# A change to a kernel

A Trainium2 kernel in Tile for eight cores. Each change is traced through the code before it is run; then its result is given, and at the end why.

## The inputs

From the reference program:

~~~python
kernel_name = 'mk_prb_d1_jaxref_r8_febe3a'
~~~

The reference program's inputs, by name, type and shape, before any split over the cores:

~~~text
L0_attn_x: bfloat16 [1, 1024, 256]
L0_attn_wq: bfloat16 [256, 256]
L0_attn_wk: bfloat16 [256, 256]
L0_attn_wv: bfloat16 [256, 256]
L0_attn_wo: bfloat16 [256, 256]
L0_ffn_gate_weight: bfloat16 [64, 256]
L0_ffn_w_gate: bfloat16 [64, 256, 96]
L0_ffn_w_up: bfloat16 [64, 256, 96]
L0_ffn_w_down: bfloat16 [64, 96, 256]
~~~

## The kernel

This version passes the check below. Lines that stand in the diff are not repeated here, as marked.

~~~python
import numpy as np
import ml_dtypes
import concourse.bass as bass
from concourse import mybir
BF = mybir.dt.bfloat16
F32 = mybir.dt.float32
ACT = mybir.ActivationFunctionType
ALU = mybir.AluOpType
AX = mybir.AxisListType
PE = mybir.EngineType.PE
CORES = ("core_a", "core_b", "hbm")
# ... lines 12 to 17 stand in the diff
        "L0_attn_wo": (None, CORES),
        "L0_ffn_w_gate": (CORES, None, None),
        "L0_ffn_w_up": (CORES, None, None),
        "L0_ffn_w_down": (CORES, None, None),
    }
def _tables():
# ... lines 24 to 36 stand in the diff
        g, r = divmod(c, 32)
        if r < 16:
            row = (g % 2) * 16 + r
            selq[row, c] = 1.0
# ... lines 41 to 51 stand in the diff
    sin = np.repeat(np.sin(ang), 2, axis=1).T
    cos = np.repeat(np.cos(ang), 2, axis=1).T
    cs = np.concatenate([cos] * 4 + [sin] * 4, axis=0)
# ... lines 55 to 80 stand in the diff
        wo = cp.tile([128, 2, 32], BF, name="wo")
# ... lines 82 to 349 stand in the diff
~~~

## The check

Each version is built for the chip and then run in the instruction-level simulator with its race detector on. The run must end, and the outputs must be finite and agree with the reference within bounds. A version can fail by a data race, a semaphore race, a deadlock, NaN or inf, wrong values, a read of memory that it has not written, or a refusal by the build. The simulator fills memory that was never written with NaN and refuses most reads of bytes that still belong to an earlier tile. Tile gives a tile its slot at its first write; tiles of one tag take their slots in the order in which the code first writes them, while other ready work may be reordered; a deadlock over slots is found when the kernel is built.

## Change 1, to the kernel above

~~~diff
--- before.py
+++ after.py
@@ -12,6 +12,7 @@
 GROUP = [list(range(8))]
 def input_shard_spec():
     return {
+        "L0_attn_x": (None, CORES, None),
         "L0_attn_wq": (CORES, None),
         "L0_attn_wk": (CORES, None),
         "L0_attn_wv": (CORES, None),
@@ -24,13 +25,13 @@
     ident = np.eye(128, dtype=np.float32)
     proj = np.zeros((128, 160), np.float32)
     for r in range(32):
-        proj[r, r] = 0.25
-        proj[32 + r, 32 + r] = 1.0
+        proj[r, r] = 0.5
+        proj[32 + r, 32 + r] = 0.5
         proj[64 + r, 128 + r] = 1.0
         src = r ^ 1
         sign = -1.0 if r % 2 == 0 else 1.0
-        proj[src, 64 + r] = 0.25 * sign
-        proj[32 + src, 96 + r] = sign
+        proj[src, 64 + r] = 0.5 * sign
+        proj[32 + src, 96 + r] = 0.5 * sign
     selq = np.zeros((128, 128), np.float32)
     selk = np.zeros((128, 128), np.float32)
     for c in range(128):
@@ -41,11 +42,7 @@
             selq[64 + row, c] = 1.0
             selk[32 + row, c] = 1.0
             selk[96 + row, c] = 1.0
-    onehot = np.zeros((128, 256), np.float32)
-    for g in range(2):
-        for r in range(128):
-            onehot[4 * g + r // 32, g * 128 + r] = 1.0
-    consts = np.concatenate([ident, proj, selq, selk, onehot], axis=1)
+    consts = np.concatenate([ident, proj, selq, selk], axis=1)
     pos = np.arange(1024, dtype=np.float32)[:, None]
     inv = (10000.0 ** (-(np.arange(0, 16, 2, dtype=np.float32) / 16))).astype(np.float32)
     ang = (pos * inv).astype(np.float32)
@@ -55,26 +52,29 @@
     return consts.astype(ml_dtypes.bfloat16), cs.astype(ml_dtypes.bfloat16)
 def kernel(tc, ins, outs):
     nc = tc.nc
-    out = outs[0]
+    with tc.manual_schedule():
+        _kernel(tc, nc, ins, outs[0])
+def _kernel(tc, nc, ins, out):
     x = ins["L0_attn_x"]
     gate = ins["L0_ffn_gate_weight"]
     consts_np, cs_np = _tables()
     consts_d = nc.inline_tensor(consts_np, name="consts_tab")
     cs_d = nc.inline_tensor(cs_np, name="rope_tab")
-    xt = x[0, :, :].rearrange("(t p) d -> p t d", p=128)
-    pid = nc.sync.partition_id()
     with (
         tc.sbuf_pool(name="const", bufs=1) as cp,
         tc.sbuf_pool(name="work", bufs=1) as wp,
-        tc.sbuf_pool(name="exps", bufs=12) as ep,
-        tc.sbuf_pool(name="ffn", bufs=4) as fp,
-        tc.psum_pool(name="acc", bufs=1) as accp,
-        tc.psum_pool(name="gu", bufs=4) as gup,
-        tc.psum_pool(name="misc", bufs=2) as mp,
+        tc.sbuf_pool(name="exps", bufs=4) as ep,
+        tc.sbuf_pool(name="ffn", bufs=3) as fp,
+        tc.psum_pool(name="big", bufs=2) as bigp,
+        tc.psum_pool(name="gu", bufs=3) as gup,
+        tc.psum_pool(name="misc", bufs=1) as mp,
     ):
-        xs = cp.tile([128, 8, 256], BF, name="xs")
+        def ps_tile(shape, dt=F32):
+            return gup.tile(shape, dt, name="gu")
+        def ms_tile(shape, dt=F32):
+            return mp.tile(shape, dt, name="ms")
         xo = cp.tile([128, 256], BF, name="xo")
-        cst = cp.tile([128, 800], BF, name="cst")
+        cst = cp.tile([128, 544], BF, name="cst")
         cs = cp.tile([128, 1024], BF, name="cs")
         wqkv = cp.tile([96, 256], BF, name="wqkv")
         gw = cp.tile([64, 256], BF, name="gw")
@@ -82,268 +82,308 @@
         wg = cp.tile([128, 8, 2, 96], BF, name="wg")
         wu = cp.tile([128, 8, 2, 96], BF, name="wu")
         wd = cp.tile([128, 2, 3, 256], BF, name="wd")
+        wgp = cp.tile([128, 2, 2, 3, 4, 32], BF, name="wgp")
+        wup = cp.tile([128, 2, 2, 3, 4, 32], BF, name="wup")
+        mhalf = cp.tile([128, 1], F32, name="mhalf")
+        va = cp.tile([128, 8, 2, 17], BF, name="va")
+        warm = cp.tile([128, 512], BF, name="warm")
+        nc.sync.dma_start(out=xo[:], in_=x[0, :, :])
         nc.scalar.dma_start(out=cst[:], in_=consts_d[:, :])
-        for c in range(4):
-            nc.sync.dma_start(out=xs[:, 2 * c:2 * c + 2, :], in_=xt[:, 2 * c:2 * c + 2, :])
-        nc.sync.dma_start(out=xo[:], in_=x[0, bass.ds(pid * 128, 128), :])
+        nc.sync.dma_start(out=wg[:], in_=ins["L0_ffn_w_gate"][:, :, :].rearrange("e (p k) i -> p e k i", k=2))
         nc.scalar.dma_start(out=wqkv[0:32, :], in_=ins["L0_attn_wq"][:, :])
         nc.scalar.dma_start(out=wqkv[32:64, :], in_=ins["L0_attn_wk"][:, :])
+        nc.sync.dma_start(out=wu[:], in_=ins["L0_ffn_w_up"][:, :, :].rearrange("e (p k) i -> p e k i", k=2))
         nc.scalar.dma_start(out=wqkv[64:96, :], in_=ins["L0_attn_wv"][:, :])
-        nc.gpsimd.dma_start(out=gw[:], in_=gate[:, :])
-        nc.gpsimd.dma_start(out=cs[:], in_=cs_d[:, :])
-        nc.gpsimd.dma_start(out=wo[:], in_=ins["L0_attn_wo"][:, :].rearrange("(a p) f -> p a f", p=128))
-        nc.sync.dma_start(out=wg[:], in_=ins["L0_ffn_w_gate"][:, :, :].rearrange("e (p k) i -> p e k i", k=2))
-        nc.sync.dma_start(out=wu[:], in_=ins["L0_ffn_w_up"][:, :, :].rearrange("e (p k) i -> p e k i", k=2))
+        nc.scalar.dma_start(out=gw[:], in_=gate[:, :])
+        nc.sync.dma_start(out=cs[:], in_=cs_d[:, :])
+        nc.sync.dma_start(out=wo[:], in_=ins["L0_attn_wo"][:, :].rearrange("(a p) f -> p a f", p=128))
         nc.sync.dma_start(
             out=wd[:],
-            in_=ins["L0_ffn_w_down"][:, :, :].rearrange("(g e) (i j) h -> (e i) g j h", g=2, j=3),
-        )
+            in_=ins["L0_ffn_w_down"][:, :, :].rearrange("(g e) (i j) h -> (e i) g j h", g=2, j=3))
         ident = cst[:, 0:128]
         projm = cst[0:96, 128:288]
         selq = cst[:, 288:416]
         selk = cst[:, 416:544]
-        onehot = cst[0:8, 544:800].rearrange("p (g r) -> p g r", g=2)
-        wgp = cp.tile([128, 2, 2, 3, 4, 32], BF, name="wgp")
-        wup = cp.tile([128, 2, 2, 3, 4, 32], BF, name="wup")
-        mhalf = cp.tile([128, 8], F32, name="mhalf")
+        nc.vector.memset(warm[:], 0.0)
         nc.gpsimd.memset(mhalf[:], -0.5)
+        nc.gpsimd.memset(va[:, :, :, 16], 1.0)
+        tiny = wp.tile([128, 1], F32, name="tiny")
+        nc.scalar.activation(out=tiny[:], in_=warm[:, 0:1], func=ACT.Exp)
+        def keep_warm(n, cols=512):
+            for _ in range(n):
+                pw = ms_tile([128, 512])
+                nc.tensor.matmul(pw[:, 0:cols], lhsT=warm[:, 0:128], rhs=warm[:, 0:cols], start=True, stop=True)
+        st = wp.tile([128, 6], F32, name="st")
+        mv = wp.tile([128, 2], F32, name="mv")
+        ve = wp.tile([128, 1], F32, name="ve")
+        rs = wp.tile([128, 1], F32, name="rs")
+        nc.vector.bn_stats(out=st[:], in_=xo[:])
+        nc.vector.bn_aggr(out=mv[:], in_=st[:])
+        nc.vector.tensor_scalar(out=ve[:], in0=mv[:, 1:2], scalar1=1e-5, scalar2=None, op0=ALU.add)
+        nc.gpsimd.tensor_tensor(out=rs[:], in0=ve[:], in1=mhalf[:], op=ALU.pow)
+        xof = wp.tile([128, 256], F32, name="xof")
+        xohl = wp.tile([128, 2, 256], BF, name="xohl")
+        nc.vector.tensor_scalar(out=xohl[:, 0, :], in0=xo[:], scalar1=mv[:, 0:1], scalar2=rs[:, 0:1],
+                                op0=ALU.subtract, op1=ALU.mult)
+        nc.vector.tensor_scalar(out=xof[:], in0=xo[:], scalar1=mv[:, 0:1], scalar2=rs[:, 0:1],
+                                op0=ALU.subtract, op1=ALU.mult)
+        xoT = wp.tile([128, 2, 2, 128], BF, name="xoT")
+        px = ps_tile([128, 2, 128], BF)
+        for k in range(2):
+            nc.tensor.transpose(px[:, k, :], xohl[:, 0, k::2], ident)
+        nc.vector.tensor_copy(out=xoT[:, 0, :, :], in_=px[:])
+        nc.vector.tensor_tensor(out=xohl[:, 1, :], in0=xof[:], in1=xohl[:, 0, :], op=ALU.subtract)
+        xnA = cp.tile([128, 8, 256], BF, name="xnA")
+        xs = cp.tile([128, 8, 256], BF, name="xs")
+        with tc.collective(replica_groups=GROUP, shared_outs=[xnA[:], xs[:]], sems=2, stream="x") as cc:
+            inc = cc.remote_dma_broadcast_einops(
+                xnA[:], xoT[:, 0, :, :].rearrange("p k t -> p (k t)"), remote_sem=cc.sems[0],
+                repeat="R p f -> S p R f")
+            cc.wait_inc(cc.sems[0], inc, acquire=[xnA[:]])
+            inc = cc.remote_dma_broadcast_einops(xs[:], xo[:], remote_sem=cc.sems[1], repeat="R p f -> S p R f")
+            cc.wait_inc(cc.sems[1], inc, acquire=[xs[:]])
         for g in range(2):
             for src, dst in ((wg, wgp), (wu, wup)):
                 for k in range(2):
                     nc.gpsimd.tensor_copy(
                         out=dst[:, g, k, :, :, :],
                         in_=src[:, 4 * g:4 * g + 4, k, :].rearrange("p e (i j) -> p j e i", j=3))
-        def stats(src, mv):
-            st = wp.tile([128, 6], F32, name="st", bufs=4)
-            nc.vector.bn_stats(out=st[:], in_=src)
-            nc.vector.bn_aggr(out=mv, in_=st[:])
-        def rstd_of(mv, n, name):
-            ve = wp.tile([128, n], F32, name=name + "v")
-            rs = wp.tile([128, n], F32, name=name)
-            nc.vector.tensor_scalar(out=ve[:], in0=mv, scalar1=1e-5, scalar2=None, op0=ALU.add)
-            nc.gpsimd.tensor_tensor(out=rs[:], in0=ve[:], in1=mhalf[:, 0:n], op=ALU.pow)
-            return rs
-        xn = cp.tile([128, 8, 256], BF, name="xn")
-        mv = cp.tile([128, 8, 2], F32, name="mv")
-        for c in range(4):
-            for t in (2 * c, 2 * c + 1):
-                stats(xs[:, t, :], mv[:, t, :])
-            rs = rstd_of(mv[:, 2 * c:2 * c + 2, 1], 2, f"rs{c}")
-            for i, t in enumerate((2 * c, 2 * c + 1)):
-                nc.vector.tensor_scalar(
-                    out=xn[:, t, :], in0=xs[:, t, :], scalar1=mv[:, t, 0:1], scalar2=rs[:, i:i + 1],
-                    op0=ALU.subtract, op1=ALU.mult)
-        mvo = wp.tile([128, 2], F32, name="mvo")
-        stats(xo[:], mvo[:])
-        rso = rstd_of(mvo[:, 1:2], 1, "rso")
-        xof = wp.tile([128, 256], F32, name="xof")
-        xohl = wp.tile([128, 2, 256], BF, name="xohl")
-        nc.vector.tensor_scalar(out=xof[:], in0=xo[:], scalar1=mvo[:, 0:1], scalar2=rso[:, 0:1],
-                                op0=ALU.subtract, op1=ALU.mult)
-        nc.vector.tensor_copy(out=xohl[:, 0, :], in_=xof[:])
-        nc.vector.tensor_tensor(out=xohl[:, 1, :], in0=xof[:], in1=xohl[:, 0, :], op=ALU.subtract)
-        with tc.manual_schedule(engines={PE}):
-            wprj = cp.tile([128, 2, 160], BF, name="wprj")
-            pw = mp.tile([128, 2, 160], F32, name="pm")
+        gwT = cp.tile([128, 2, 64], BF, name="gwT")
+        pg = ps_tile([128, 2, 64], BF)
+        for k in range(2):
+            nc.tensor.transpose(pg[:, k, :], gw[:, k::2], ident[0:64, 0:64])
+        nc.scalar.copy(out=gwT[:], in_=pg[:])
+        wprj = cp.tile([128, 2, 160], BF, name="wprj")
+        pw = ps_tile([128, 2, 160])
+        for k in range(2):
+            nc.tensor.matmul(pw[:, k, :], lhsT=wqkv[:, k::2], rhs=projm, start=(k == 0), stop=True,
+                             skip_group_check=True)
+        nc.scalar.copy(out=wprj[:], in_=pw[:])
+        px = ps_tile([128, 2, 128], BF)
+        for k in range(2):
+            nc.tensor.transpose(px[:, k, :], xohl[:, 1, k::2], ident)
+        nc.scalar.copy(out=xoT[:, 1, :, :], in_=px[:])
+        pl = ps_tile([128, 64])
+        for n, (a, k) in enumerate(((0, 0), (0, 1), (1, 0), (1, 1))):
+            nc.tensor.matmul(pl[:], lhsT=xoT[:, a, k, :], rhs=gwT[:, k, :], start=(n == 0), stop=(n == 3))
+        lg = wp.tile([128, 64], F32, name="lg")
+        nc.vector.tensor_copy(out=lg[:], in_=pl[:])
+        m8 = wp.tile([128, 8], F32, name="m8")
+        nc.vector.max(out=m8[:], in_=lg[:])
+        rest = wp.tile([128, 64], F32, name="rest")
+        negm = wp.tile([128, 1], F32, name="negm")
+        nc.vector.tensor_scalar(out=negm[:], in0=m8[:, 0:1], scalar1=-1.0, scalar2=None, op0=ALU.mult)
+        nc.vector.match_replace(out=rest[:], in_to_replace=m8[:], in_values=lg[:], imm_value=-3e38)
+        ea = wp.tile([128, 64], F32, name="ea")
+        er = wp.tile([128, 64], F32, name="er")
+        nc.scalar.activation(out=ea[:], in_=lg[:], func=ACT.Exp, bias=negm[:, 0:1])
+        nc.scalar.activation(out=er[:], in_=rest[:], func=ACT.Exp, bias=negm[:, 0:1])
+        es = wp.tile([128, 64], F32, name="es")
+        den = wp.tile([128, 1], F32, name="den")
+        nc.vector.tensor_tensor(out=es[:], in0=ea[:], in1=er[:], op=ALU.subtract)
+        nc.vector.tensor_reduce(out=den[:], in_=es[:], axis=AX.X, op=ALU.add)
+        rden = wp.tile([128, 1], F32, name="rden")
+        nc.vector.reciprocal(out=rden[:], in_=den[:])
+        wt = wp.tile([128, 64], BF, name="wt")
+        nc.vector.tensor_scalar(out=wt[:], in0=es[:], scalar1=rden[:, 0:1], scalar2=0.5, op0=ALU.mult, op1=ALU.mult)
+        pt = ps_tile([64, 128], BF)
+        nc.tensor.transpose(pt[:], wt[:], ident)
+        wT = cp.tile([64, 128], BF, name="wT")
+        nc.vector.tensor_copy(out=wT[:], in_=pt[:])
+        wown = nc.dram_tensor("wown", [8, 8, 128], BF)
+        with tc.collective(replica_groups=GROUP, shared_outs=[wown[:, :, :]], sems=1, stream="w") as cc:
+            inc = cc.remote_dma_broadcast_einops(wown[:, :, :], wT[:], remote_sem=cc.sems[0],
+                                                 rearrange="R (S e) p -> S e R p")
+            cc.wait_inc(cc.sems[0], inc, acquire=[wown[:, :, :]])
+        wB = cp.tile([128, 2, 1024], BF, name="wB")
+        wf = wown[:, :, :].rearrange("e r p -> e (r p)")
+        for g in range(2):
+            nc.sync.dma_start(out=wB[:, g, :],
+                              in_=wf[4 * g:4 * g + 4, :].unsqueeze(1).broadcast_to([4, 32, 1024]))
+        wo4 = wp.tile([128, 2, 4, 32], BF, name="wo4")
+        nc.vector.tensor_copy(out=wo4[:], in_=wo[:].unsqueeze(2).broadcast_to([128, 2, 4, 32]))
+        woT = cp.tile([128, 2, 128], BF, name="woT")
+        pwo = ps_tile([128, 2, 128], BF)
+        for a in range(2):
+            nc.tensor.transpose(pwo[:, a, :], wo4[:, a, :, :].rearrange("p g f -> p (g f)"), ident)
+        nc.scalar.copy(out=woT[:], in_=pwo[:])
+        qT = cp.tile([128, 1024], BF, name="qT")
+        kT = cp.tile([128, 1024], BF, name="kT")
+        bqk = cp.tile([128, 1024], BF, name="bqk")
+        def xn_of(k, hf):
+            return xnA[:, 4 * hf:4 * hf + 4, 128 * k:128 * k + 128]
+        def qk_raw(hf):
+            lo = 512 * hf
+            pq = ps_tile([128, 4, 128])
             for k in range(2):
-                nc.tensor.matmul(pw[:, k, :], lhsT=wqkv[:, k::2], rhs=projm, start=(k == 0), stop=True,
-                                 skip_group_check=True)
-            nc.scalar.copy(out=wprj[:], in_=pw[:])
-            gwT = cp.tile([128, 2, 64], BF, name="gwT")
-            woT = cp.tile([32, 2, 128], BF, name="woT")
-            pg = mp.tile([128, 2, 64], BF, name="pm")
-            for k in range(2):
-                nc.tensor.transpose(pg[:, k, :], gw[:, k::2], ident[0:64, 0:64])
-            nc.scalar.copy(out=gwT[:], in_=pg[:])
-            pwo = mp.tile([32, 2, 128], BF, name="pm")
-            for k in range(2):
-                nc.tensor.transpose(pwo[:, k, :], wo[:, k, :], ident)
-            nc.scalar.copy(out=woT[:], in_=pwo[:])
-            xnT = cp.tile([128, 2, 1024], BF, name="xnT")
-            qT = cp.tile([128, 1024], BF, name="qT")
-            kT = cp.tile([128, 1024], BF, name="kT")
-            bqk = cp.tile([128, 1024], BF, name="bqk")
-            va = cp.tile([128, 8, 2, 17], BF, name="va")
-            nc.gpsimd.memset(va[:, :, :, 16], 1.0)
-            def project(hf):
-                lo = 512 * hf
+                nc.tensor.matmul(pq[:], lhsT=wprj[:, k, 0:128], rhs=xn_of(k, hf), start=(k == 0), stop=(k == 1))
+            nc.vector.tensor_tensor(out=bqk[:, lo:lo + 512], in0=pq[:].rearrange("p a b -> p (a b)"),
+                                    in1=cs[:, lo:lo + 512], op=ALU.mult)
+        def values_proj(hf):
+            pv = ms_tile([128, 4, 32])
+            for i in range(4):
                 for k in range(2):
-                    px = mp.tile([128, 512], BF, name="pm")
-                    for i in range(4):
-                        nc.tensor.transpose(px[:, 128 * i:128 * i + 128], xn[:, 4 * hf + i, k::2], ident)
-                    nc.any.tensor_copy(out=xnT[:, k, lo:lo + 512], in_=px[:])
-                pq = mp.tile([128, 512], F32, name="pm")
+                    nc.tensor.matmul(pv[:, i, :], lhsT=xnA[:, 4 * hf + i, 128 * k:128 * k + 128],
+                                     rhs=wprj[:, k, 128:160], start=(i == 0 and k == 0), stop=(k == 1),
+                                     skip_group_check=True)
+            nc.vector.tensor_copy(out=va[:, 4 * hf:4 * hf + 4, :, 0:16],
+                                  in_=pv[:].rearrange("p t (h d) -> p t h d", h=2))
+        def rope(hf):
+            lo = 512 * hf
+            pk = ps_tile([128, 512])
+            nc.tensor.matmul(pk[:], lhsT=selk, rhs=bqk[:, lo:lo + 512], start=True, stop=True)
+            nc.vector.tensor_copy(out=kT[:, lo:lo + 512], in_=pk[:])
+            pq = ps_tile([128, 512])
+            nc.tensor.matmul(pq[:], lhsT=selq, rhs=bqk[:, lo:lo + 512], start=True, stop=True)
+            nc.scalar.copy(out=qT[:, lo:lo + 512], in_=pq[:])
+        def scores(hf, j):
+            q0 = 512 * hf
+            qa = max(q0, 128 * j)
+            w = q0 + 512 - qa
+            ex = ep.tile([128, 2, 512], BF, name="ex")
+            sc = bigp.tile([128, 2, 512], F32, name="big")
+            for h in range(2):
+                r0 = 32 * (h + 2 * (j % 2))
+                nc.tensor.matmul(sc[:, h, 0:w], lhsT=kT[r0:r0 + 32, 128 * j:128 * j + 128],
+                                 rhs=qT[r0:r0 + 32, qa:qa + w], start=True, stop=True)
+            nc.scalar.activation(out=ex[:, :, 0:w], in_=sc[:, :, 0:w], func=ACT.Exp)
+            if 128 * j >= q0:
+                nc.gpsimd.affine_select(out=ex[:, :, 0:128], in_=ex[:, :, 0:128], pattern=[[0, 2], [1, 128]],
+                                        compare_op=ALU.is_ge, fill=0.0, base=0, channel_multiplier=-1)
+            return ex, qa
+        def values(hf, j, ex, qa, po):
+            for i in range(4):
+                if 4 * hf + i < j:
+                    continue
+                c0 = 512 * hf + 128 * i - qa
+                for h in range(2):
+                    nc.tensor.matmul(po[:, i, h, :], lhsT=ex[:, h, c0:c0 + 128], rhs=va[:, j, h, :],
+                                     start=(j == 0 and i == 0 and h == 0), stop=(j == 4 * hf + i),
+                                     skip_group_check=True)
+        def attended(po):
+            rd = wp.tile([128, 4, 2], F32, name="rd", bufs=2)
+            nc.vector.reciprocal(out=rd[:], in_=po[:, :, :, 16])
+            at = wp.tile([128, 4, 2, 16], BF, name="at", bufs=2)
+            nc.vector.tensor_tensor(out=at[:], in0=po[:, :, :, 0:16],
+                                    in1=rd[:].unsqueeze(3).broadcast_to([128, 4, 2, 16]), op=ALU.mult)
+            return at
+        def att_transpose(at):
+            pa = ps_tile([128, 128], BF)
+            nc.tensor.transpose(pa[:], at[:].rearrange("p t h d -> p (t h d)"), ident)
+            aT = wp.tile([128, 128], BF, name="aT", bufs=2)
+            nc.vector.tensor_copy(out=aT[:], in_=pa[:])
+            return aT
+        def out_proj(aT, acc):
+            for i in range(4):
+                nc.tensor.matmul(acc[:, i, :], lhsT=aT[32 * i:32 * i + 32, :],
+                                 rhs=woT[32 * i:32 * i + 32, :, :].rearrange("f a j -> f (a j)"),
+                                 start=(i % 2 == 0), stop=False, skip_group_check=True,
+                                 tile_position=(32 * i, 0))
+        def gate_up(hf, c, tanh):
+            g, j = divmod(c, 3)
+            lo = 512 * hf
+            pg_ = ps_tile([128, 4, 128])
+            pu_ = ps_tile([128, 4, 128])
+            for wsb, dst in ((wgp, pg_), (wup, pu_)):
                 for k in range(2):
-                    nc.tensor.matmul(pq[:], lhsT=wprj[:, k, 0:128], rhs=xnT[:, k, lo:lo + 512],
-                                     start=(k == 0), stop=(k == 1))
-                nc.vector.tensor_tensor(out=bqk[:, lo:lo + 512], in0=pq[:], in1=cs[:, lo:lo + 512], op=ALU.mult)
-                pv = mp.tile([128, 4, 32], F32, name="pm")
-                for i in range(4):
-                    for k in range(2):
-                        t = 4 * hf + i
-                        nc.tensor.matmul(pv[:, i, :], lhsT=xnT[:, k, 128 * t:128 * t + 128],
-                                         rhs=wprj[:, k, 128:160], start=(i == 0 and k == 0), stop=(k == 1),
-                                         skip_group_check=True)
-                nc.vector.tensor_copy(out=va[:, 4 * hf:4 * hf + 4, :, 0:16],
-                                      in_=pv[:].rearrange("p t (h d) -> p t h d", h=2))
-                for sel, dst in ((selq, qT), (selk, kT)):
-                    ps = mp.tile([128, 512], F32, name="pm")
-                    nc.tensor.matmul(ps[:], lhsT=sel, rhs=bqk[:, lo:lo + 512], start=True, stop=True)
-                    nc.scalar.copy(out=dst[:, lo:lo + 512], in_=ps[:])
-            def router():
-                xoT = wp.tile([128, 2, 2, 128], BF, name="xoT")
-                px = mp.tile([128, 2, 2, 128], BF, name="pm")
-                for a in range(2):
-                    for k in range(2):
-                        nc.tensor.transpose(px[:, a, k, :], xohl[:, a, k::2], ident)
-                nc.scalar.copy(out=xoT[:], in_=px[:])
-                pl = mp.tile([128, 64], F32, name="pm")
-                for n, (a, k) in enumerate(((0, 0), (0, 1), (1, 0), (1, 1))):
-                    nc.tensor.matmul(pl[:], lhsT=xoT[:, a, k, :], rhs=gwT[:, k, :], start=(n == 0), stop=(n == 3))
-                lg = wp.tile([128, 64], F32, name="lg")
-                nc.vector.tensor_copy(out=lg[:], in_=pl[:])
-                m8 = wp.tile([128, 8], F32, name="m8")
-                nc.vector.max(out=m8[:], in_=lg[:])
-                rest = wp.tile([128, 64], F32, name="rest")
-                nc.vector.match_replace(out=rest[:], in_to_replace=m8[:], in_values=lg[:], imm_value=-3e38)
-                negm = wp.tile([128, 1], F32, name="negm")
-                nc.vector.tensor_scalar(out=negm[:], in0=m8[:, 0:1], scalar1=-1.0, scalar2=None, op0=ALU.mult)
-                ea = wp.tile([128, 64], F32, name="ea")
-                er = wp.tile([128, 64], F32, name="er")
-                nc.scalar.activation(out=ea[:], in_=lg[:], func=ACT.Exp, bias=negm[:, 0:1])
-                nc.scalar.activation(out=er[:], in_=rest[:], func=ACT.Exp, bias=negm[:, 0:1])
-                es = wp.tile([128, 64], F32, name="es")
-                den = wp.tile([128, 1], F32, name="den")
-                nc.vector.tensor_tensor(out=es[:], in0=ea[:], in1=er[:], op=ALU.subtract)
-                nc.vector.tensor_reduce(out=den[:], in_=es[:], axis=AX.X, op=ALU.add)
-                rden = wp.tile([128, 1], F32, name="rden")
-                nc.vector.reciprocal(out=rden[:], in_=den[:])
-                wt = wp.tile([128, 64], BF, name="wt")
-                nc.vector.tensor_scalar(out=wt[:], in0=es[:], scalar1=rden[:, 0:1], scalar2=None, op0=ALU.mult)
-                pt = mp.tile([64, 128], BF, name="pm")
-                nc.tensor.transpose(pt[:], wt[:], ident)
-                wT = cp.tile([64, 128], BF, name="wT")
-                nc.vector.tensor_copy(out=wT[:], in_=pt[:])
-                return wT
-            wB = cp.tile([128, 2, 1024], BF, name="wB")
-            def weights_in(wT):
-                wown = cp.tile([8, 8, 128], BF, name="wown")
-                with tc.collective(replica_groups=GROUP, shared_outs=[wown[:]], sems=1) as cc:
-                    (recv,) = cc.sems
-                    inc = cc.remote_dma_broadcast_einops(
-                        wown[:], wT[:], remote_sem=recv, rearrange="R (S e) p -> S e R p")
-                    cc.wait_inc(recv, inc, acquire=[wown[:]])
-                return wown
-            def expand(wown):
-                wf = wown[:].rearrange("e r p -> e (r p)")
-                for g in range(2):
-                    for hf in range(2):
-                        pb = mp.tile([128, 512], F32, name="pm")
-                        nc.tensor.matmul(pb[:], lhsT=onehot[:, g, :], rhs=wf[:, 512 * hf:512 * hf + 512],
-                                         start=True, stop=True)
-                        nc.scalar.copy(out=wB[:, g, 512 * hf:512 * hf + 512], in_=pb[:])
-            def attention(hf, acc):
-                q0 = 512 * hf
-                exps = []
-                po = mp.tile([128, 4, 2, 17], F32, name="pm")
-                first = [True]
-                def values(j, ex, qa):
-                    for i in range(4):
-                        if 4 * hf + i < j:
-                            continue
-                        c0 = q0 + 128 * i - qa
-                        for h in range(2):
-                            nc.tensor.matmul(po[:, i, h, :], lhsT=ex[:, h, c0:c0 + 128], rhs=va[:, j, h, :],
-                                             start=first[0], stop=(j == 4 * hf + i), skip_group_check=True)
-                            first[0] = False
-                pend = None
-                for j in range(4 * hf + 4):
-                    qa = max(q0, 128 * j)
-                    w = q0 + 512 - qa
-                    ex = ep.tile([128, 2, 512], BF, name="ex")
-                    for h in range(2):
-                        r0 = 32 * (h + 2 * (j % 2))
-                        ps = gup.tile([128, 512], F32, name="gu")
-                        nc.tensor.matmul(ps[:, 0:w], lhsT=kT[r0:r0 + 32, 128 * j:128 * j + 128],
-                                         rhs=qT[r0:r0 + 32, qa:qa + w], start=True, stop=True)
-                        nc.scalar.activation(out=ex[:, h, 0:w], in_=ps[:, 0:w], func=ACT.Exp)
-                    if 128 * j >= q0:
-                        nc.gpsimd.affine_select(out=ex[:, :, 0:128], in_=ex[:, :, 0:128],
-                                                pattern=[[0, 2], [1, 128]], compare_op=ALU.is_ge, fill=0.0,
-                                                base=0, channel_multiplier=-1)
-                    if pend:
-                        values(*pend)
-                    pend = (j, ex, qa)
-                values(*pend)
-                rd = wp.tile([128, 4, 2], F32, name="rd", bufs=2)
-                nc.vector.reciprocal(out=rd[:], in_=po[:, :, :, 16])
-                at = wp.tile([128, 4, 2, 16], BF, name="at", bufs=2)
-                nc.vector.tensor_tensor(out=at[:], in0=po[:, :, :, 0:16],
-                                        in1=rd[:].unsqueeze(3).broadcast_to([128, 4, 2, 16]), op=ALU.mult)
-                pa = mp.tile([32, 512], BF, name="pm")
-                for i in range(4):
-                    nc.tensor.transpose(pa[:, 128 * i:128 * i + 128],
-                                        at[:, i, :, :].rearrange("p h d -> p (h d)"), ident)
-                aT = wp.tile([32, 512], BF, name="aT", bufs=2)
-                nc.scalar.copy(out=aT[:], in_=pa[:])
-                for i in range(4):
-                    nc.tensor.matmul(acc[:, i, :], lhsT=aT[:, 128 * i:128 * i + 128],
-                                     rhs=woT[:].rearrange("f a j -> f (a j)"), start=(i % 2 == 0), stop=False,
-                                     skip_group_check=True)
-            def ffn(hf, acc):
-                lo = 512 * hf
-                pend = []
-                def down(g, j, hh, last):
-                    for i in range(4):
-                        nc.tensor.matmul(acc[:, i, :], lhsT=hh[:, 128 * i:128 * i + 128], rhs=wd[:, g, j, :],
-                                         start=False, stop=last, skip_group_check=True)
-                for g in range(2):
-                    for j in range(3):
-                        pg_ = gup.tile([128, 512], F32, name="gu")
-                        pu_ = gup.tile([128, 512], F32, name="gu")
-                        for wsb, dst in ((wgp, pg_), (wup, pu_)):
-                            for k in range(2):
-                                nc.tensor.matmul(dst[:], lhsT=wsb[:, g, k, j, :, :].rearrange("p e i -> p (e i)"),
-                                                 rhs=xnT[:, k, lo:lo + 512], start=(k == 0), stop=(k == 1))
-                        sg = fp.tile([128, 512], BF, name="sg")
-                        nc.scalar.activation(out=sg[:], in_=pg_[:], func=ACT.Silu)
-                        sw = fp.tile([128, 512], BF, name="sw")
-                        nc.gpsimd.tensor_tensor(out=sw[:], in0=sg[:], in1=wB[:, g, lo:lo + 512], op=ALU.mult)
-                        hh = fp.tile([128, 512], BF, name="hh")
-                        nc.vector.tensor_tensor(out=hh[:], in0=sw[:], in1=pu_[:], op=ALU.mult)
-                        pend.append((g, j, hh))
-                        if len(pend) > 1:
-                            down(*pend.pop(0), last=False)
-                down(*pend.pop(0), last=True)
-            def finish(hf, acc):
-                part = cp.tile([128, 4, 256], BF, name=f"part{hf}")
-                nc.vector.scalar_tensor_tensor(out=part[:], in0=xs[:, 4 * hf:4 * hf + 4, :], scalar=0.125,
-                                               in1=acc[:], op0=ALU.mult, op1=ALU.add)
-                red = cp.tile([128, 128], BF, name=f"red{hf}")
-                fin = cp.tile([128, 8, 128], BF, name=f"fin{hf}")
-                pin = part[:].rearrange("p t (c f) -> p (t c) f", c=2)
-                with tc.collective(replica_groups=GROUP, shared_outs=[red[:]], shared_ins=[pin], sems=1) as cc:
-                    (recv,) = cc.sems
-                    inc = cc.remote_dma_broadcast_einops(red[:], pin, remote_sem=recv,
-                                                         reduce="R p S f -> S p f", op=ALU.add)
-                    cc.wait_inc(recv, inc, acquire=[red[:]], acquire_for_writing=[pin])
-                with tc.collective(replica_groups=GROUP, shared_outs=[fin[:]], sems=1) as cc:
-                    (recv,) = cc.sems
-                    inc = cc.remote_dma_broadcast_einops(fin[:], red[:], remote_sem=recv, repeat="R p f -> S p R f")
-                    cc.wait_inc(recv, inc, acquire=[fin[:]])
-                nc.sync.dma_start(
-                    out=out[0, 512 * hf:512 * hf + 512, :].rearrange("(t p) d -> p t d", p=128),
-                    in_=fin[:].rearrange("p (t c) f -> p t (c f)", c=2))
-            project(0)
-            wT = router()
-            wown = weights_in(wT)
-            project(1)
-            accA = accp.tile([128, 4, 256], F32, name="acc")
-            attention(0, accA)
-            expand(wown)
-            ffn(0, accA)
-            finish(0, accA)
-            accB = accp.tile([128, 4, 256], F32, name="acc")
-            attention(1, accB)
-            ffn(1, accB)
-            finish(1, accB)
+                    nc.tensor.matmul(dst[:], lhsT=wsb[:, g, k, j, :, :].rearrange("p e i -> p (e i)"),
+                                     rhs=xn_of(k, hf), start=(k == 0), stop=(k == 1))
+            pgf = pg_[:].rearrange("p a b -> p (a b)")
+            puf = pu_[:].rearrange("p a b -> p (a b)")
+            sg = fp.tile([128, 512], BF, name="sg")
+            hh = fp.tile([128, 512], BF, name="hh", bufs=9)
+            sw = fp.tile([128, 512], BF, name="sw", bufs=7)
+            if tanh:
+                nc.scalar.activation(out=sg[:], in_=pgf, func=ACT.Tanh, scale=0.5)
+                tg = fp.tile([128, 512], BF, name="tg")
+                nc.vector.scalar_tensor_tensor(out=tg[:], in0=sg[:], scalar=1.0, in1=pgf, op0=ALU.add, op1=ALU.mult)
+                nc.vector.tensor_tensor(out=sw[:], in0=tg[:], in1=puf, op=ALU.mult)
+            else:
+                nc.scalar.activation(out=sg[:], in_=pgf, func=ACT.Silu)
+                nc.vector.scalar_tensor_tensor(out=sw[:], in0=sg[:], scalar=2.0, in1=puf, op0=ALU.mult, op1=ALU.mult)
+            return sw, hh, g, lo
+        def weigh(sw, hh, g, lo):
+            nc.gpsimd.tensor_tensor(out=hh[:], in0=sw[:], in1=wB[:, g, lo:lo + 512], op=ALU.mult)
+        def down(c, hh, acc, last):
+            g, j = divmod(c, 3)
+            for i in range(4):
+                nc.tensor.matmul(acc[:, i, :], lhsT=hh[:, 128 * i:128 * i + 128], rhs=wd[:, g, j, :],
+                                 start=False, stop=last, skip_group_check=True)
+        def partial(hf, acc):
+            part = cp.tile([128, 4, 256], BF, name=f"part{hf}")
+            nc.vector.scalar_tensor_tensor(out=part[:], in0=xs[:, 4 * hf:4 * hf + 4, :], scalar=0.125,
+                                           in1=acc[:], op0=ALU.mult, op1=ALU.add)
+            return part
+        def reduce_start(hf, part):
+            red = cp.tile([128, 128], BF, name=f"red{hf}")
+            pin = part[:].rearrange("p t (c f) -> p (t c) f", c=2)
+            with tc.collective(replica_groups=GROUP, shared_outs=[red[:]], shared_ins=[pin], sems=1,
+                               stream=f"r{hf}") as cc:
+                inc = cc.remote_dma_broadcast_einops(red[:], pin, remote_sem=cc.sems[0],
+                                                     reduce="R p S f -> S p f", op=ALU.add)
+                cc.wait_inc(cc.sems[0], inc, acquire=[red[:]], acquire_for_writing=[pin])
+            return red
+        def gather_out(hf, red):
+            fin = cp.tile([128, 8, 128], BF, name=f"fin{hf}")
+            with tc.collective(replica_groups=GROUP, shared_outs=[fin[:]], sems=1, stream=f"g{hf}") as cc:
+                inc = cc.remote_dma_broadcast_einops(fin[:], red[:], remote_sem=cc.sems[0],
+                                                     repeat="R p f -> S p R f")
+                cc.wait_inc(cc.sems[0], inc, acquire=[fin[:]])
+            nc.sync.dma_start(
+                out=out[0, 512 * hf:512 * hf + 512, :].rearrange("(t p) d -> p t d", p=128),
+                in_=fin[:].rearrange("p (t c) f -> p t (c f)", c=2))
+        qk_raw(0)
+        values_proj(0)
+        rope(0)
+        qk_raw(1)
+        values_proj(1)
+        h_a = []
+        units = [(0, j) for j in range(4)] + [(1, j) for j in range(8)]
+        po = [None, None]
+        ats = [None, None]
+        prev = None
+        def close(unit):
+            hf, j, ex, qa = unit
+            if j == 0:
+                po[hf] = ms_tile([128, 4, 2, 17])
+            values(hf, j, ex, qa, po[hf])
+            if j == 4 * hf + 3:
+                ats[hf] = attended(po[hf])
+        for n, (hf, j) in enumerate(units):
+            ex, qa = scores(hf, j)
+            if prev:
+                close(prev)
+            prev = (hf, j, ex, qa)
+            if n == 0:
+                rope(1)
+            if n % 2 == 1:
+                h_a.append(gate_up(0, n // 2, True))
+            if n >= 6 and h_a:
+                weigh(*h_a[n - 6]) if n - 6 < len(h_a) else None
+        close(prev)
+        acc = [None, None]
+        acc[0] = bigp.tile([128, 4, 256], F32, name="big")
+        aT = [att_transpose(ats[0]), None]
+        out_proj(aT[0], acc[0])
+        h_b = []
+        for c in range(6):
+            h_b.append(gate_up(1, c, False))
+            down(c, h_a[c][1], acc[0], c == 5)
+            if c == 0:
+                aT[1] = att_transpose(ats[1])
+                acc[1] = bigp.tile([128, 4, 256], F32, name="big")
+                out_proj(aT[1], acc[1])
+            if c >= 1:
+                weigh(*h_b[c - 1])
+            if c >= 2:
+                down(c - 2, h_b[c - 2][1], acc[1], False)
+            if c == 5:
+                part_a = partial(0, acc[0])
+        weigh(*h_b[5])
+        red_a = reduce_start(0, part_a)
+        down(4, h_b[4][1], acc[1], False)
+        down(5, h_b[5][1], acc[1], True)
+        part_b = partial(1, acc[1])
+        red_b = reduce_start(1, part_b)
+        gather_out(0, red_a)
+        gather_out(1, red_b)
~~~

### Trace

1. The hunks, in order.
 - `input_shard_spec` gains `"L0_attn_x": (None, CORES, None)`, so `x` becomes 128 rows per core.
 - `proj` weights 0.25 and 1.0 become 0.5 and 0.5. `onehot` goes and `cst` shrinks to 544 columns.
 - The whole body moves under `tc.manual_schedule()`. PSUM pools become `big` (2), `gu` (3), `misc` (1).
 - The loads are reordered; `mhalf`, `va`, `warm` and `tiny` are set early.
 - Own-row normalisation feeds collective `x` into `xnA` and `xs`.
 - The router's weights go through the DRAM tensor `wown`, and `wB` is loaded by DMA.
 - `wo4`/`woT` hold four row copies. `out_proj` uses row slices and `tile_position=(32 * i, 0)`.
 - Attention units, gate/up and down are interleaved by hand. Collectives are split into `reduce_start` and `gather_out`.

2. Constants. q·k was scaled 0.25·1 and is now 0.5·0.5, and the rotated halves carry the same factors. Columns 128+160+128+128 = 544 match `cst` and the slices up to `416:544`. Consistent.

3. Own rows. Previously `xo` read `x[0, bass.ds(pid * 128, 128), :]`; now the shard is 128 rows. The expert weights use the same `CORES` split, and the old `"R (S e) p -> S e R p"` already relied on that order matching the rank. `xnA[p, R, 128k+t]` holds channel 2p+k of row 128R+t, which is what `wqkv[:, k::2]` and `"e (p k) i -> p e k i"` pair with. `xs[p, R, f]` equals the old `(t p)` layout. Both carry an `acquire` before use.

4. PSUM space. `big` is [128, 2, 512] F32, 4096 bytes, two banks, times two = 4. `gu` takes 3 and `misc` 1. Total 8 of 8 banks.

5. Slots of `big`: can the manual order lock? Twelve `sc` tiles alternate; each is freed by its Exp. `acc[0]` is the 13th and waits on the 11th's Exp; `acc[1]` is the 14th and waits on the 12th's. Neither Exp waits on later PE work, so no cycle arises.

6. Slots of `ms`: `pv` of half 0, `pv` of half 1, `po[0]`, `po[1]`. `po[1]` is first written at the close of (1,0), issued at n=5; `attended(po[0])` was issued at n=4. `keep_warm` is never called. Closes.

7. Slots of `hh` (9), `sw` (7). `weigh` runs for n=6..11 on `h_a[0]`..`h_a[5]`; `gate_up` appends at n=1,3,5,7,9,11, so `h_a[5]` exists at n=11. The 10th `hh` is `h_b[3]`, written at c=4, after `down(0, ...)` at c=0 released the first. The 8th `sw` is `h_b[1]`, made at c=1, after `h_a[0]` was weighed at n=6. Fine. `gu` tiles are drained by ScalarE and VectorE ops issued beside them.

8. Arithmetic of the gate. Half 0: `(tanh(g/2)+1)*g` is 2·silu(g), times u. Half 1: `scalar=2.0` times Silu, times u. `wt` carries an extra 0.5, so both come out right. Operand legality: `tg` reads `sg` in SBUF and `pgf` in PSUM; `sw` reads one PSUM operand; `weigh` on GPSIMD reads only SBUF. Within the one-PSUM-input rule.

9. `wB`. `wf[4g:4g+4]` repeated 32 times gives 128 rows in (e i) order, matching `"p e i -> p (e i)"`. The destination is [128, 1024] and the source [4, 32, 1024]; the element counts agree, and the printed lines do not decide whether the builder wants equal ranks. `wown` is written whole by the collective and acquired before the loads.

10. Scores. `r0 = 32 * (h + 2 * (j % 2))`: j=0 uses rows 0 and 32, j=1 uses 64 and 96. Do two row tiles share a bank? `sc[:, 0, :]` and `sc[:, 1, :]` are each 512 F32 = 2048 bytes, one bank per h. Units j and j+2 reuse a slot only after its Exp. So the row tiles stay in separate banks.

11. Values. `start` is set only for j=0, i=0, h=0, clearing the single bank of `po`; the other columns find clear bits and overwrite. For (0,1), i=0 is skipped; for (1,7) only i=3 remains with c0 = 512+384-896 = 0. Correct.

12. `out_proj`. The lines are `lhsT=aT[32 * i:32 * i + 32, :]`, output `acc[:, i, :]`, `tile_position=(32 * i, 0)`. Before the change `aT` was [32, 512], so all four matmuls sat on rows 0-31; now i=0,1,2,3 sit on row tiles 0, 32, 64, 96. `acc` is [128, 4, 256] F32, so i is 1024 bytes: i=0 and i=1 fall in the first bank, i=2 and i=3 in the second. Each output spans all 128 partitions, so all four quadrants are shared within each pair.

13. Does anything hold i=1 until i=0 is finished? They are consecutive PE instructions, with no instruction of another engine between, both reading the same finished `aT`. The Trainium skill's TensorE page says matmuls on different row groups run concurrently, starting about 4 ns apart, and finish in issue order; that does not stop overlap. With 256 columns each, the streams overlap almost completely.

14. Does the memory permit it? The Trainium skill's PSUM page says different row tiles may not access one bank at once, that software must synchronise them, and that such writes into one bank and quadrant raise a collision (at 4 or more fp32 columns). Tile gives two TensorE instructions of one tensor queue order only, which does not cover row tiles. Here there are 256 columns, one tile, and no semaphore between. The same pair recurs for i=2,3 and again for `acc[1]`.

15. Values there would be right if serialised: rows 32i hold (h, d) of block i and `woT` repeats the weights at those rows; `start=(i % 2 == 0)` clears each bank once. So the defect is the unordered sharing of the bank.

16. Weighing. Slots, masks, scales and layouts hold up. The DMA shape in step 9 and the DRAM target of the collective remain a smaller risk of refusal. The conflict in steps 12 to 14 stands on every schedule, as program order fixes the adjacency. The forecast is a PSUM bank conflict between row tiles in `out_proj`, provided that the race detector covers two writes by one engine.

Verdict before the run: it fails with a data race (chance of passing: 36 in 100).

### Result

The version failed with a data race.

~~~text
concourse.bass_interp.WorkerRaceCondition: Worker process crashed during simulation: 2 (exit code 1), 4 (exit code 1), 5 (exit code 1), 7 (exit code 1)
Worker 2 raised bass_rust.PsumBankConflict: PSUM bank conflict (core 1): PE WRITE(big_517) and the earlier PE WRITE(big_517) both use PSUM bank 0, partitions 0-31, and nothing orders them: the earlier instruction is PE instruction #322 and engine PE is only synchronized with PE instructions through #320. PSUM collision: two Tensor Engine matmuls from different row tiles (stationary operands at SBUF partitions 0 and 32, tiling mode 32x128) write the same PSUM bank quadrant (partitions 0-127 and 0-127) without ordering. The PE array runs different row tiles of one tiling mode concurrently; on tr [cut]
Prior Instruction I-522 :  PE Matmult out=[dt.float32@big_517_set:[[1024, 128], [1, 256]]] in=[dt.bfloat16@woT_235_set:[[256, 32], [1, 256]], dt.bfloat16@aT_520_set:[[128, 32], [1, 128]]] start_tensor_calc=True stop_tensor_calc=False tile_size=(32, 128) tile_position=(0, 0) ldweights=False  layer=timed_kernel
Current Instruction I-523 :  PE Matmult out=[dt.float32@big_517_set+256:[[1024, 128], [1, 256]]] in=[dt.bfloat16@woT_235_set+8192:[[256, 32], [1, 256]], dt.bfloat16@aT_520_set+4096:[[128, 32], [1, 128]]] start_tensor_calc=False stop_tensor_calc=False tile_size=(32, 128) tile_position=(32, 0) ldweights=False  layer=timed_kernel
Prior Instruction Traceback:
File "kernel.py", line 56, in kernel
_kernel(tc, nc, ins, outs[0])
File "kernel.py", line 367, in _kernel
out_proj(aT[0], acc[0])
File "kernel.py", line 278, in out_proj
nc.tensor.matmul(acc[:, i, :], lhsT=aT[32 * i:32 * i + 32, :],
~~~

## Trying a fix

Steps 12 to 14 found this. I-522 and I-523 are `out_proj` with i=0 and i=1: partitions 0 and 32, `big_517` and `big_517+256`, PSUM bank 0; PE #322 is unordered beyond #320. Zero-padded full-row weights remove the row tiles; the single transpose stays.

~~~diff
--- before.py
+++ after.py
@@ -203,9 +203,11 @@
         wo4 = wp.tile([128, 2, 4, 32], BF, name="wo4")
         nc.vector.tensor_copy(out=wo4[:], in_=wo[:].unsqueeze(2).broadcast_to([128, 2, 4, 32]))
-        woT = cp.tile([128, 2, 128], BF, name="woT")
+        woT = cp.tile([128, 4, 2, 128], BF, name="woT")
+        nc.vector.memset(woT[:], 0.0)
         pwo = ps_tile([128, 2, 128], BF)
         for a in range(2):
             nc.tensor.transpose(pwo[:, a, :], wo4[:, a, :, :].rearrange("p g f -> p (g f)"), ident)
-        nc.scalar.copy(out=woT[:], in_=pwo[:])
+        for i in range(4):
+            nc.scalar.copy(out=woT[32 * i:32 * i + 32, i, :, :], in_=pwo[32 * i:32 * i + 32, :, :])
         qT = cp.tile([128, 1024], BF, name="qT")
         kT = cp.tile([128, 1024], BF, name="kT")
@@ -276,8 +278,7 @@
         def out_proj(aT, acc):
             for i in range(4):
-                nc.tensor.matmul(acc[:, i, :], lhsT=aT[32 * i:32 * i + 32, :],
-                                 rhs=woT[32 * i:32 * i + 32, :, :].rearrange("f a j -> f (a j)"),
-                                 start=(i % 2 == 0), stop=False, skip_group_check=True,
-                                 tile_position=(32 * i, 0))
+                nc.tensor.matmul(acc[:, i, :], lhsT=aT[:],
+                                 rhs=woT[:, i, :, :].rearrange("f a j -> f (a j)"),
+                                 start=(i % 2 == 0), stop=False, skip_group_check=True)
         def gate_up(hf, c, tanh):
             g, j = divmod(c, 3)
~~~

All four `out_proj` matmuls now use all 128 rows, so queue order covers their shared banks. Rows outside block i meet zeros, so the sums are unchanged. `woT` grows from 512 to 2048 bytes per partition, and PSUM slots stay as they were. `scores` keeps its row tiles in separate banks. The remaining risk is a later fault, in the reduction or the gathers, that the crash hid. Chance of passing: 83 in 100.

The patched version passed the check.

The run confirms that the patch clears the reported conflict and that no later check fails; the patched version was not run on a chip. It cures the fault: `out_proj` now uses no row tiles, so queue order is enough. It gives up the four 32-row tiles, but keeps the single transpose. The hunks were tested only together. No other place needs mending: `scores` gives each row tile its own bank.

## Why change 1 failed

The deciding rule stands in the message and in the Trainium skill's PSUM page: different row tiles may not write one bank and quadrant at the same time, and software must order them. Before the change all four matmuls sat on rows 0 to 31, one row tile, where queue order is enough. A chip would meet the fault too: that page measured error 1004 at four or more fp32 columns per matmul.

The trace in hindsight. The forecast was right, and steps 12 to 14 decided it. Step 1 is loose in one clause: of the two, the normalisation feeds only `xnA`, while `xs` is broadcast from `xo`, the rows as loaded. Step 16's proviso, "provided that the race detector covers two writes by one engine", is settled: it does. Step 9 left open whether the builder accepts the [4, 32, 1024] source, and step 16 whether it accepts a collective into DRAM. The failing version was built and reached simulation, and the patched version keeps both lines and passes, so neither is refused. Step 10's separation of the score matmuls by bank agrees with the patched version, which leaves them alone.

To carry over. When a change puts matmuls on different row tiles, check whether any two of them with no wait between write one PSUM bank and quadrant; queue order on TensorE does not separate them.
